# A change to a kernel

A Trainium2 kernel in raw Bass. Each change is traced through the code before it is run; then its result is given, and at the end why.

## The inputs

From the reference program:

~~~python
kernel_name = 'mk_gnn_resnorm_d4_gnn_r8_439c59'
~~~

The reference program's inputs, by name, type and shape:

~~~text
x: float32 [12500, 32]
src: int32 [400000]
dst: int32 [400000]
edge_attr_3: float32 [400000, 3]
edge_weight: float32 [400000]
node_vec1: float32 [12500, 1]
L0_gnn_w: float32 [4, 32, 32]
L0_gnn_fc_w: float32 [1, 64]
L0_gnn_fc_b: float32 [1]
L0_gnn_bias: float32 [32]
L1_gnn_W: float32 [32, 32]
L1_gnn_b: float32 [32]
L2_gnn_w1: float32 [1, 64]
L2_gnn_b1: float32 [64]
L2_gnn_w2: float32 [64, 384]
L2_gnn_b2: float32 [384]
L3_gnn_W1: float32 [32, 64]
L3_gnn_b1: float32 [64]
L3_gnn_W2: float32 [64, 32]
L3_gnn_b2: float32 [32]
~~~

## The kernel

This version passes the check below. Parts that the changes do not touch are left out, as marked.

~~~python
import concourse.bass as bass
import concourse.mybir as mybir
import numpy as np
from contextlib import ExitStack
from math import factorial, pi, sqrt
F32 = mybir.dt.float32
BF16 = mybir.dt.bfloat16
I32 = mybir.dt.int32
U8 = mybir.dt.uint8
ALU = mybir.AluOpType
ACT = mybir.ActivationFunctionType
AX = mybir.AxisListType
P = 128
# ... lines 14 to 22 left out
TE = E // P
HEADS = 4
# ... lines 25 to 29 left out
SLOTS = 4
GPS = 4
TPS = GPS * TILES_PER_GROUP
MAX_GROUPS = (E + W * (GROUP - 1)) // GROUP
ITERS = -(-MAX_GROUPS // (SLOTS * GPS))
STEPS = ITERS * SLOTS
NG = STEPS * GPS
NT = NG * TILES_PER_GROUP
# ... lines 38 to 48 left out
MC = 1 << LOGC
# ... lines 50 to 52 left out
XGPS = 2
# ... lines 54 to 88 left out
CM = HEADS * (F + 1) + 1
# ... lines 90 to 140 left out
def resnorm_gnn_kernel(nc, a, out):
    ctx = ExitStack()
    with ctx:
        def sb(name, shape, dt=F32):
            return ctx.enter_context(nc.sbuf_tensor(name, shape, dt))
        def sem(name):
            return ctx.enter_context(nc.semaphore(name))
        def dram(name, shape):
            return nc.dram_tensor(name, shape, F32, kind="Internal").ap()
# ... lines 150 to 163 left out
        arena = sb("arena", [P, W * CM + W * C0])
        acc = arena[:, 0:W * CM]
        tabx = arena[:, W * CM:W * CM + W * C0].rearrange("p (w c) -> p w c", c=C0)
        srcs = sb("srcs", [P, TE], I32)
        dsts = sb("dsts", [P, TE], I32)
        key_att = sb("key_att", [P, NT], BF16)
# ... lines 170 to 173 left out
        hot = sb("hot", [P, 2, TPS, P])
# ... lines 175 to 201 left out
        iota = sb("iota", [P, P])
        iotaw = iota[:, 0:W]
        ident = sb("ident", [P, P])
        identb = sb("identb", [P, P], BF16)
        ones = sb("ones", [P, P])
        before = sb("before", [P, P])
# ... lines 208 to 242 left out
        hotb = [hot[:, b, :, :].rearrange("p t n -> p (t n)").bitcast(BF16)[:, 0:TPS * P]
                .rearrange("p (t n) -> p t n", n=P) for b in range(2)]
        hotT = sb("hotT", [P, 2, TPS, P], BF16)
# ... lines 246 to 251 left out
        carry = hotT[0:HEADS, :, :, :].rearrange("p b t n -> p (b t n)").bitcast(F32)[:, 0:9 * QROWS]             .rearrange("p (c q) -> p c q", c=9)
        carried = sb("carried", [P, 2, HEADS])
        starts = hot[:, :, :, :].rearrange("p b t n -> p (b t n)").bitcast(BF16)[:, 0:M]
        red = sb("red", [P, 2, TPS, CR])
        am = sb("am", [P, TPS, HEADS])
        zz = sb("zz", [P, 2, TPS, HEADS])
        logit = sb("logit", [P, TPS, HEADS])
        msg = sb("msg", [P, TPS, CM])
# ... lines 260 to 265 left out
        prod = srcs[:, 0:4 * 640].bitcast(F32).rearrange("p (t r k) -> p t r k", t=TPS // 2, k=16)
# ... lines 267 to 271 left out
        w1row = sb("w1row", [9 * TPS, HID + 1])
        w1parts = sb("w1parts", [9 * TPS, 3, HID + 1], BF16)
        row_of = sb("row_of", [9 * TPS, 3, TPS])
        w1sel = sb("w1sel", [9 * TPS, TPS, HID + 1], BF16)
        w1tmp = hotT[0:9 * TPS, :, :, :].rearrange("p b t n -> p (b t n)").bitcast(F32)[:, 0:TPS * (HID + 1)] \
            .rearrange("p (t h) -> p t h", t=TPS)
        b1col = sb("b1col", [HID + 1, 1])
        w2raw = sb("w2raw", [HID + 1, 384])
# ... lines 280 to 287 stand in the diff
        fcw = sb("fcw", [P, 2 * F])
        vrow = sb("vrow", [P, 2, HEADS, F])
        gm = sb("gm", [P, 1, HEADS])
        fcb = sb("fcb", [P, 1])
        bias0 = sb("bias0", [P, F])
        w1T = sb("w1T", [F, F])
        bias1 = sb("bias1", [P, F])
        g3w1 = sb("g3w1", [F, H2])
# ... lines 296 to 305 left out
        def chunk_rows(s, c):
            size = XGPS * CHUNK_EDGES * 3 * c
            return srcs[:, s * size // 2:(s + 1) * size // 2].bitcast(BF16).rearrange("p (g c) -> p g c", g=XGPS)
        hotT_row = [hotT[:, b, :, :].rearrange("p t n -> p (t n)") for b in range(2)]
        yb = hot[:, :, :, :].rearrange("p b t n -> p (b t n)")[:, 0:2 * PW * P].rearrange("p (b w n) -> p b w n", b=2, w=PW)
        yT = srcs[:, 0:2 * PW * P].bitcast(F32).rearrange("p (b w n) -> p b w n", b=2, w=PW)
        hb = msg[:, :, :].rearrange("p t c -> p (t c)")[:, 0:2 * PW * H2].rearrange("p (b w c) -> p b w c", b=2, w=PW)
        hT = dsts[0:H2, 0:2 * PW * P].bitcast(F32).rearrange("p (b w n) -> p b w n", b=2, w=PW)
# ... lines 314 to 319 stand in the diff
        loaded = sem("loaded")
        consts = sem("consts")
        digits_hot = sem("digits_hot")
        digits_used = sem("digits_used")
        digits_kept = sem("digits_kept")
        digits_turned = sem("digits_turned")
        pairs_hot = sem("pairs_hot")
        pairs_used = sem("pairs_used")
# ... lines 328 to 370 left out
        tab_sent = sem("tab_sent")
        pay_in = [sem(f"pay_in{s}") for s in range(SLOTS)]
        nbr_in = [sem(f"nbr_in{s}") for s in range(SLOTS)]
        rec_in = [sem(f"rec_in{s}") for s in range(SLOTS)]
        rec_out = [sem(f"rec_out{s}") for s in range(SLOTS)]
        gat_in = {p_: [sem(f"gat_in{p_}_{s}") for s in range(SLOTS)] for p_ in (0, 3)}
        att_in = [sem(f"att_in{s}") for s in range(SLOTS)]
# ... lines 378 to 383 stand in the diff
        am_ready = sem("am_ready")
        logit_ready = sem("logit_ready")
        prob_ready = sem("prob_ready")
        msg_ready = sem("msg_ready")
        dT_raw = sem("dT_raw")
        dT_ready = sem("dT_ready")
        hid_raw = sem("hid_raw")
# ... lines 391 to 424 left out
        def nbr_count(k, i):
            return (i + (k * ITERS + 1)) * 16
        def gat_count(pas, i):
            return i * (16 * TPS) + 16 * TPS
        PE_ENGINE, DVE_ENGINE, ACT_ENGINE = mybir.EngineType.PE, mybir.EngineType.DVE, mybir.EngineType.Activation
        def group_windows(eng, which, win_tab, n):
            _, (word,) = nc.values_load_multi_w_load_instructions(
                win_tab[0:1, bass.ds(n, 1)], engines=(which,), min_val=0, max_val=(1 << (WIN_BITS * GPS)) - 1,
# ... lines 433 to 447 left out
        def _(sp):
            def load(dst, src):
                sp.dma_start(dst, src).then_inc(loaded, 16)
            sp.dma_start(srcs[:, :], a["src"].rearrange("(p t) -> p t", p=P)).then_inc(keys_in, 16)
            sp.dma_start(dsts[:, :], a["dst"].rearrange("(p t) -> p t", p=P)).then_inc(keys_in, 16)
# ... lines 453 to 473 left out
            def send_table(k, dst, c):
                sp.wait_ge(tab_ready, k + 1)
                view = tabx[:, :, :].rearrange("p w c -> p (w c)")[:, 0:W * c].rearrange("p (w c) -> p w c", c=c)
                sp.dma_start(node_rows(dst), view).then_inc(tab_sent, 16)
            def chunk_number_loads(pas, numbers):
                size = SLOTS * XGPS
                with sp.Fori(0, KEY_ITERS) as i:
                    for r in range(RING):
                        first = i * (RING * size) + r * size
                        sp.to_reg(first)
                        sp.wait_ge(step_done, i * KEYS + (BASE[pas] + (r + 2 - RING) * SLOTS))
                        sp.dma_start(nbx[:, r, :], numbers[:, bass.ds(first, size)]).then_inc(nbx_in[r], 16)
            def spread_moves(k, c, keys, rows):
                rows_v = rows.rearrange("(n p g) c -> p n g c", p=P, g=XGPS)
                keys_v = keys.rearrange("(m b) c -> m (b c)", b=SLOTS)
                def key_load(m, r):
                    sp.dma_start(row_keys_in[r], keys_v[bass.ds(m, 1), :].to_broadcast([P, SLOTS * XGPS * XGROUP])).then_inc(row_key_landed[r], 16)
                def step(i, s, final):
                    n = i * KEYS + s
                    if not final and s % SLOTS == SLOTS - 1:
# ... lines 494 to 496 left out
                    sp.dma_start(rows_v[:, bass.ds(n, 1), :, :],
# ... lines 498 to 501 left out
                with sp.Fori(0, KEY_ITERS - 1) as i:
# ... lines 503 to 506 left out
            def record_round(i, first, final):
                for s in range(SLOTS):
# ... lines 509 to 512 left out
                    if not final:
                        sp.dma_start(nbr[:, s, :], ids_dst[:, bass.ds(i * (SLOTS * TPS) + s * TPS, TPS)]).then_inc(nbr_in[s], 16)
# ... lines 515 to 520 left out
            def edge_round(i, late_store, late_load, first=False, late_step=None):
                for s in range(SLOTS):
# ... lines 523 to 531 left out
                    if first:
                        sp.wait_ge(step_done, BASE[PASS_L2] + s + 1)
                    else:
                        sp.wait_ge(hot_ready, i * SLOTS + (BASE[PASS_L2] + s + 1 - SLOTS))
# ... lines 536 to 550 left out
            def neighbour_load(i, s):
                sp.dma_start(nbr[:, s, :], nbr_src[:, bass.ds(i * (SLOTS * TPS) + s * TPS, TPS)]).then_inc(nbr_in[s], 16)
# ... lines 553 to 594 left out
            for s in range(SLOTS):
                sp.wait_ge(staged_out[s], 16 * ITERS)
# ... lines 597 to 599 left out
        def _(pool):
# ... lines 601 to 616 left out
            g.tensor_copy(identb[:, :], ident[:, :]).then_inc(consts, 1)
# ... lines 618 to 691 left out
            def chunk_gather(k, pas, c, rows):
                for s in range(SLOTS):
                    pool.wait_ge(spread_out[s], 16 * XITERS * (k + 1))
                with pool.Fori(0, KEY_ITERS) as i:
                    for r in range(RING):
                        pool.wait_ge(nbx_in[r], i * 16 + (16 * k * KEY_ITERS + 16))
                        for s in range(SLOTS):
                            pool.wait_ge(sums_ready, i * KEYS + (SUMS_BASE[pas] + r * SLOTS + s + 1 - SLOTS))
# ... lines 700 to 708 left out
            def geometry(n, s, stage, first=False):
# ... lines 710 to 717 left out
                else:
                    pool.wait_ge(geo_ops, n * GEO_OPS + 2)
                    pool.nop(nofuse=True)
                    g.tensor_tensor(g_v[:, b, :, :, 8:16], tA, tB, ALU.subtract).then_inc(geo_ops, 1)
            def radial_gather():
                def step(i, s, gathers, geo, with_late=False, first_late=False):
                    n = i * SLOTS + s
                    s1, s2 = (s + 1) % SLOTS, (s + 2) % SLOTS
                    if gathers:
                        gather_step(PASS_L2, i + (s + 2) // SLOTS, s2, False, range(0, TPS // 2))
# ... lines 728 to 730 left out
                    if gathers:
                        gather_step(PASS_L2, i + (s + 2) // SLOTS, s2, False, range(TPS // 2, TPS))
# ... lines 733 to 740 left out
                with pool.Fori(1, LATE_ROUNDS) as i:
                    for s in range(SLOTS):
                        step(i, s, True, True, True)
                with pool.Fori(LATE_ROUNDS, ITERS - 1) as i:
                    for s in range(SLOTS):
                        step(i, s, True, True)
                for s in range(SLOTS):
                    step(ITERS - 1, s, s < SLOTS - 2, s < SLOTS - 1)
# ... lines 749 to 757 left out
        def _(act):
            s_ = nc.scalar
            roots = [0]
            def root(dst, src):
                roots[0] += 1
                act.wait_ge(sq_in, roots[0])
                s_.activation(dst, src, ACT.Sqrt).then_inc(sq_out, 1)
            act.sem_inc(step_done, SLOTS)
# ... lines 766 to 770 left out
            with nc.allow_non_contiguous_dma(reason="one key per row"):
# ... lines 772 to 784 left out
            def hold(part, log, first, ahead=1):
                set_count[0] += ahead
                act.wait_ge(operand_set, set_count[0])
                s_.copy(sort_held(part, log, first), first).then_inc(operand_held, 1)
# ... lines 789 to 825 left out
            for s in range(SLOTS):
                act.wait_ge(adst_out[s], 16 * ITERS)
# ... lines 828 to 831 left out
            for s in range(SLOTS):
                act.wait_ge(staged_out[s], 16 * ITERS)
            act.wait_ge(seg_stored, 16)
            def attention_loads(i, s):
                tiles = bass.ds(i * (SLOTS * TPS) + s * TPS, TPS)
                act.wait_ge(step_done, i * SLOTS + (BASE[PASS_ATT] + s + 1))
                act.dma_start(gat[:, s, :, :], staged_v[:, tiles, :]).then_inc(att_in[s], 16)
                act.dma_start(emax[:, s, :, :].rearrange("p t h -> p (t h)"),
                              max_tiles[:, bass.ds(i * (SLOTS * TPS * HEADS) + s * TPS * HEADS, TPS * HEADS)]).then_inc(att_in[s], 16)
            def attention_transposes(n, s):
                act.wait_ge(tp_done, n + 1)
# ... lines 843 to 861 stand in the diff
                attention_step(ITERS - 1, s, True)
            def spread_rows(k, c, keys, rows):
                c3 = 3 * c
                rows_v = rows.rearrange("(n p g) c -> p n g c", p=P, g=XGPS)
                keys_v = keys.rearrange("(m b) c -> m (b c)", b=SLOTS)
                def key_load(m, r):
                    act.dma_start(row_keys_in[r], keys_v[bass.ds(m, 1), :].to_broadcast([P, SLOTS * XGPS * XGROUP])).then_inc(row_key_landed[r], 16)
                def step(i, s, first, final):
# ... lines 870 to 874 left out
                    if k:
                        s_.copy(chunk_rows(slot, c), banks[:, 2 * (s % 2):2 * (s % 2) + 2, 0:CHUNK_EDGES * c3]).then_inc(spread_read, 1)
                        return
                    s_.copy(chunk_rows(slot, c)[:, 0, :], bank[2 * (s % 2)][:, 0:CHUNK_EDGES * c3]).then_inc(spread_read, 1)
                    act.wait_ge(spread_read, n + (k * XSTEPS + 3))
                    act.wait_ge(spread_half, n + 1)
                    act.dma_start(rows_v[:, bass.ds(n, 1), :, :],
                                  chunk_rows(slot, c).rearrange("p (a g) c -> p a g c", a=1)).then_inc(spread_out[slot], 16)
                    if not final and s % SLOTS == SLOTS - 1:
# ... lines 884 to 890 left out
                with act.Fori(1, KEY_ITERS - 1) as i:
# ... lines 892 to 895 left out
            def project(k, m, second):
                with act.Fori(0, BATCHES // 2) as j:
                    for b in range(2):
                        act.wait_ge(yT_raw, j * 2 + (k * BATCHES + b + 1))
                        s_.copy(yT[0:m, b, :, :].rearrange("p w n -> p (w n)"), turned[b][0:m, :]).then_inc(yT_ready, 1)
                    if second:
                        for b in range(2):
                            act.wait_ge(hT_raw, j * 2 + (b + 1))
                            s_.copy(hT[:, b, :, :].rearrange("p w n -> p (w n)"), turned[b][0:H2, :]).then_inc(hT_ready, 1)
# ... lines 905 to 911 left out
            def weight_parts(i, s):
                act.wait_ge(pay_in[s], pay_count(PASS_L2, i))
                three = payv(s, PASS_L2).rearrange("p t c -> p (t c)").bitcast(BF16).rearrange("p (t c) -> p t c", c=2 * REC)[:, :, 4:7]
                s_.copy(wparts[:, s % 2, :, :].rearrange("p (k a) t -> p k a t", a=3),
                        three.rearrange("p t (k a) -> p k a t", a=1).to_broadcast([P, 3, 3, TPS])).then_inc(parts_made, 1)
            def keep_sums(n, q, win):
                act.wait_ge(acc_summed, n * GPS + (q + 1))
                s_.copy(acc[:, bass.ds(win * C2, C2)], bank[0][:, q * C2:(q + 1) * C2]).then_inc(acc_kept, 1)
            def step_kept(n):
                act.wait_ge(acc_kept, n * GPS + (GPS + 1))
                act.sem_inc(step_done, 1)
            def radial_round(i, s, first, final):
                n = i * SLOTS + s
                b = s % 2
                wins = None if first else group_windows(act, ACT_ENGINE, win_dst, n - 2)
                act.wait_ge(dT_raw, n + 1)
                s_.copy(dT[:, :], bank[7][0:9 * TPS, 0:P // 2].bitcast(BF16)).then_inc(dT_ready, 1)
                if not final:
# ... lines 930 to 935 left out
                s_.copy(rx[:, b, :, 0:3], payv(s, PASS_L2)[:, :, 4:7])
                s_.copy(rx[:, b, :, 3:5], payv(s, PASS_L2)[:, :, 4:6])
                s_.copy(fT[:, b, :, 0:3, :], fv1)
                s_.copy(fT[:, b, :, 3:5, :], fv1[:, :, 0:2, :]).then_inc(geo_ready, 1)
                s_.copy(g_v[:, b, :, :, 0:8], fv1)
                s_.copy(g_s[:, b, :, 0:8], fv[:, :, 0:8]).then_inc(geo_ready, 1)
                if not first:
                    for q in range(GPS - 1):
                        keep_sums(n - 2, q, wins[q])
                act.wait_ge(hid_raw, n + 1)
                for c in range(2):
                    last = s_.activation(hid[:, b, 4 * c:4 * c + 4, :].rearrange("p t n -> p (t n)"),
                                         bank[5 + c][0:HID + 1, :], ACT.Relu, bias=b1col[:, :])
                last.then_inc(hid_ready, 1)
                if not first:
                    keep_sums(n - 2, 3, wins[3])
                for t in range(TPS):
                    last = s_.activation(hot[:, b, t, :], iota[:, :], ACT.Abs, bias=payv(s, PASS_L2)[:, t, 0:1], scale=-1.0)
# ... lines 954 to 957 left out
                s_.activation(hot[:, b, :, :], hot[:, b, :, :], ACT.Relu, bias=ones[:, 0:1], scale=-1.0).then_inc(hot_ready, 1)
            def last_sums(n):
                wins = group_windows(act, ACT_ENGINE, win_dst, n)
                for q in range(GPS):
                    keep_sums(n, q, wins[q])
# ... lines 963 to 967 left out
            with act.Fori(1, ITERS - 1) as i:
                for s in range(SLOTS):
                    radial_round(i, s, False, False)
            for s in range(SLOTS):
                radial_round(ITERS - 1, s, False, s == SLOTS - 1)
# ... lines 973 to 981 left out
        def _(pe):
            t_ = nc.tensor
            pe.wait_ge(consts, 1)
            def pair_counts():
                def step(n, b, tiles, first=False, last=False):
                    pe.wait_ge(pairs_hot, n + 1)
                    for t in range(tiles):
                        mm = t_.matmul(bank[0][0:W, 0:W], pair_hot[b][0][:, t, :], pair_hot[b][1][:, t, :],
# ... lines 990 to 994 left out
                with pe.Fori(0, (full - 1) // 2) as i:
# ... lines 996 to 999 left out
                t_.transpose(bank[1][0:W, 0:W], pairs[0], ident[0:W, 0:W]).then_inc(pairs_turned, 1)
            def source_counts():
                def step(n, b, first=False, last=False):
                    pe.wait_ge(digits_hot, n + 1)
                    for g_ in range(DSTEP):
                        mm = t_.matmul(bank[0][0:HIGH * DIGITS, 0:DIGITS * DIGITS],
# ... lines 1006 to 1010 left out
                with pe.Fori(0, (DSTEPS - 1) // 2 - 1) as i:
# ... lines 1012 to 1016 left out
                t_.matmul(bank[1][0:HIGH * DIGITS, 0:DIGITS], high_same[0:HIGH * DIGITS, :], digit_sum[0:HIGH * DIGITS, :],
                          start=True, stop=True).then_inc(digits_turned, 1)
            def window_tables(turn, lo, hi):
                pe.wait_ge(grouped, turn)
                t_.matmul(bank[2][0:W, 0:hi - lo], before[0:W, 0:W], wcount[0:W, lo:hi], start=True, stop=True).then_inc(ended, 1)
                pe.wait_ge(compared, turn)
                b = 0
                for k in range(lo, hi):
                    parts = gge[k].shape[1] // (P * 3)
                    q = gge[k].shape[1] // parts
                    for part in range(parts):
                        last = t_.matmul(bank[b][0:1, 0:q], ones[0:W, 0:1], gge[k][0:W, part * q:(part + 1) * q],
# ... lines 1029 to 1032 left out
            def sort_turns(k, first, second, log, rows, spacing):
                n = k * (TURNS + 2)
                half_blocks = (1 << log) // (2 * P)
                def turn(n, of):
                    for half in range(2):
                        pe.wait_ge(sorted_in, n + half + 1)
                        for b in range(half * half_blocks, (half + 1) * half_blocks):
                            last = t_.transpose(flat[:, b * P:(b + 1) * P], of[:, b * P:(b + 1) * P], ident[:, :])
# ... lines 1041 to 1053 left out
                for half in range(2):
                    pe.wait_ge(sorted_in, n + half + 1)
                    for b in range(half * half_blocks, (half + 1) * half_blocks):
                        lo = b // spacing * (spacing * P) + b % spacing
                        last = t_.transpose(flat[:, b * P:b * P + rows], cur[0:rows, lo:lo + (P - 1) * spacing + 1:spacing],
                                            ident[0:rows, 0:rows])
# ... lines 1060 to 1069 left out
            def segment_turns():
                size = QROWS * TILES_PER_GROUP * HEADS
                pe.wait_ge(seg_loaded, 16)
                for n, k in enumerate(reversed(range(BLOCKS))):
                    if n >= 4:
                        pe.wait_ge(seg_taken, n - 3)
                    for c in range(TILES_PER_GROUP * HEADS):
                        lo = n % 4 * 1024 + c * P
                        at = k * size + c
                        last = t_.transpose(flat[0:QROWS, lo:lo + P], arena[:, at:at + (QROWS - 1) * 8 + 1:8], ident[:, :])
                    last.then_inc(seg_turned, 1)
                pe.wait_ge(ends_made, 1)
                for c in range(4):
                    last = t_.transpose(bank[0][0:HEADS, c * P:c * P + QROWS], ends4[0:QROWS, c, :], ident[0:QROWS, 0:QROWS])
                last.then_inc(ends_turned, 1)
                pe.wait_ge(ends_made, 2)
                for c in range(2):
                    last = t_.transpose(bank[1][0:QROWS, c * HEADS:(c + 1) * HEADS], carry[:, 7 + c, :], ident[0:HEADS, 0:HEADS])
                last.then_inc(ends_turned, 1)
                pe.wait_ge(seg_taken, BLOCKS + 1)
                for k in range(BLOCKS):
                    if k >= 4:
                        pe.wait_ge(seg_taken, BLOCKS + 1 + k - 3)
                    for j in range(TILES_PER_GROUP):
                        for h in range(HEADS):
                            lo = k % 4 * 1024 + j * 512 + h * QROWS
                            at = k * (HEADS * GROUP) + h * GROUP + j
                            last = t_.transpose(flat[:, lo:lo + QROWS], arena[0:QROWS, at:at + (P - 1) * 2 + 1:2],
                                                ident[0:QROWS, 0:QROWS])
                    last.then_inc(seg_turned, 1)
            segment_turns()
            def group_sums(hots, rows, where, groups):
                tiles = TPS // groups
                for q in range(groups):
                    for h in range(tiles):
                        t = q * tiles + h
                        last = t_.matmul(where(q), hots[:, t, :], rows(t), start=(h == 0), stop=(h == tiles - 1))
                last.then_inc(sums_ready, 1)
# ... lines 1108 to 1114 stand in the diff
                pe.wait_ge(hotT_ready, n + 1)
                flat = nodesp[:, :, :, :].rearrange("p w k c -> p (w k c)")
                for t in range(TPS):
                    last = t_.matmul(bank[6][:, 12 * t:12 * t + 12], hotT[:, s % 2, t, :],
# ... lines 1119 to 1126 stand in the diff
                if more:
                    att_transposes(n + 1, (s + 1) % SLOTS)
                if not first:
                    att_sums(n - 1, (s - 1) % SLOTS)
                if more:
                    att_nodes(n + 1, (s + 1) % SLOTS)
            att_transposes(0, 0)
            att_nodes(0, 0)
            for s in range(SLOTS):
                att_step(0, s, s == 0, True)
            with pe.Fori(1, ITERS - 1) as i:
                for s in range(SLOTS):
                    att_step(i, s, False, True)
            for s in range(SLOTS):
                att_step(ITERS - 1, s, False, s < SLOTS - 1)
            att_sums(STEPS - 1, SLOTS - 1)
            def project(k, m, w_, mo, second):
                with pe.Fori(0, BATCHES // 2) as j:
                    for b in range(2):
                        pe.wait_ge(y_ready, j * 2 + (k * BATCHES + b + 1))
                        pe.nop(nofuse=True)
                        for w in range(PW):
                            last = t_.transpose(turned[b][0:m, w * P:(w + 1) * P], yb[:, b, w, 0:m], ident[:, :])
                        last.then_inc(yT_raw, 1)
                    for b in range(2):
                        pe.wait_ge(yT_ready, j * 2 + (k * BATCHES + b + 1))
                        for w in range(PW):
                            last = t_.matmul(bank[4 + b][:, w * mo:(w + 1) * mo], yT[0:m, b, w, :], w_, start=True, stop=True)
                        last.then_inc(z_ready, 1)
                    if second is not None:
                        for b in range(2):
                            pe.wait_ge(h_ready, j * 2 + (b + 1))
                            pe.nop(nofuse=True)
                            for w in range(PW):
                                last = t_.transpose(turned[b][0:H2, w * P:(w + 1) * P], hb[:, b, w, :], ident[:, :])
                            last.then_inc(hT_raw, 1)
                        for b in range(2):
                            pe.wait_ge(hT_ready, j * 2 + (b + 1))
                            for w in range(PW):
                                last = t_.matmul(bank[6 + b][:, w * F:(w + 1) * F], hT[:, b, w, :], second, start=True, stop=True)
                            last.then_inc(z_ready, 1)
            def spread_rows(k, c, win_tab):
                c3 = 3 * c
                tabs = acc[:, 0:W * c3 // 2].bitcast(BF16)
                with pe.Fori(0, XITERS) as i:
                    for s in range(SLOTS):
# ... lines 1173 to 1175 left out
                        wins = pair[s % 2 * XGPS:(s % 2 + 1) * XGPS]
                        pe.wait_ge(spread_hot, n + (k * XSTEPS + SLOTS + 1))
                        pe.wait_ge(spread_read, n + (k * XSTEPS + 1))
                        for q in range(XGPS):
                            for j in range(CHUNK_EDGES):
                                last = t_.matmul(bank[2 * (s % 2) + q][:, j * c3:(j + 1) * c3],
                                                 hotT_row[s % 2][:, q * XGROUP + j:(q + 1) * XGROUP:CHUNK_EDGES],
                                                 tabs[:, bass.ds(wins[q] * c3, c3)], start=True, stop=True)
                        last.then_inc(spread_raw, 1)
            def collect_rows(k, c, base):
                c3 = 3 * c
                with pe.Fori(0, XITERS) as i:
                    for s in range(SLOTS):
                        pe.wait_ge(hot_ready, i * SLOTS + (base + s + 1))
                        pe.wait_ge(chunks_in[s], i * 32 + (32 * k * XITERS + 32))
                        rows = chunk_rows(s, c)
                        group_sums(hotb[s % 2],
# ... lines 1193 to 1198 left out
            def weight_rows(n, s):
                pe.wait_ge(parts_made, n + 1)
                pe.nop(nofuse=True)
                t_.transpose(bank[7][0:9 * TPS, 0:P // 2].bitcast(BF16),
                             wparts[:, s % 2, :, :].rearrange("p k t -> p (k t)"), identb[:, :]).then_inc(dT_raw, 1)
            def hidden(n, half):
                pe.wait_ge(dT_ready, n + 1)
                for t in range(4 * half, 4 * half + 4):
                    last = t_.matmul(bank[5 + t // 4][0:HID + 1, (t % 4) * P:(t % 4 + 1) * P],
# ... lines 1208 to 1210 left out
            def radial_sums(n, s, q, win):
                where = bank[0][:, q * C2:(q + 1) * C2]
                if q == 0:
                    pe.wait_ge(hot_ready, n + (BASE[PASS_L2] + 1))
# ... lines 1215 to 1217 left out
                t_.matmul(where, ident[:, :], acc[:, bass.ds(win * C2, C2)], start=True, stop=False)
                for t in range(TILES_PER_GROUP * q, TILES_PER_GROUP * (q + 1)):
                    last = t_.matmul(where, hot[:, s % 2, t, :], red[:, s % 2, t, 8:CR], start=False,
                                     stop=t == TILES_PER_GROUP * (q + 1) - 1)
                last.then_inc(acc_summed, 1)
            def radial_step(i, s, first, more):
                n = i * SLOTS + s
                wins = None if first else group_windows(pe, PE_ENGINE, win_dst, n - 1)
                for p in range(TPS // 2):
# ... lines 1227 to 1229 left out
                    for h in range(2):
                        last = t_.matmul(bank[1 + 2 * (p % 2) + h][:, 0:384], hid_rows[:, s % 2, 2 * p + h, :], w2rows[:, :],
                                         start=True, stop=True)
                    last.then_inc(r_ready, 1)
                    if more and p == 0:
                        weight_rows(n + 1, (s + 1) % SLOTS)
                    if more and p == 2:
                        hidden(n + 1, 0)
                    if not first and p > 0:
                        radial_sums(n - 1, (s - 1) % SLOTS, p - 1, wins[p - 1])
                    if more and p == 3:
                        hidden(n + 1, 1)
                    if not first and p == 3:
                        radial_sums(n - 1, (s - 1) % SLOTS, 3, wins[3])
# ... lines 1244 to 1249 left out
            with pe.Fori(1, ITERS - 1) as i:
                for s in range(SLOTS):
                    radial_step(i, s, False, True)
            for s in range(SLOTS):
                radial_step(ITERS - 1, s, False, s < SLOTS - 1)
            wins = group_windows(pe, PE_ENGINE, win_dst, STEPS - 1)
            for q in range(GPS):
                radial_sums(STEPS - 1, SLOTS - 1, q, wins[q])
# ... lines 1258 to 1263 left out
        def _(dve):
# ... lines 1265 to 1287 left out
            v.memset(msg[:, :, CM - 1:CM], 1.0).then_inc(fill_set, 1)
# ... lines 1289 to 1312 left out
            def source_counts():
# ... lines 1314 to 1324 left out
                def step(n, b):
# ... lines 1326 to 1332 left out
                    v.tensor_tensor(
# ... lines 1334 to 1336 left out
                        ALU.is_equal).then_inc(digits_hot, 1)
# ... lines 1338 to 1481 left out
            def chunk_keys(k, cur):
                n_ = M // CHUNK_EDGES
                first = cur.bitcast(I32)[:, 0:M:CHUNK_EDGES]
                key, tmp = chunkA[:, 0:n_].bitcast(I32), chunkA[:, n_:MC].bitcast(I32)
# ... lines 1486 to 1641 left out
            def source_list():
# ... lines 1643 to 1662 left out
                v.tensor_copy(gm[:, 0, 0:1], iota[:, 0:1]).then_inc(listed, 1)
# ... lines 1664 to 1673 left out
            def id_list():
                key = sortA[:, 0:TE].bitcast(I32)
# ... lines 1676 to 1689 left out
            def edge_list(k, ends, others, key_tab, numbers):
# ... lines 1691 to 1701 left out
                v.tensor_copy(gm[:, 0, 0:1], iota[:, 0:1]).then_inc(row_keys_made, 1)
# ... lines 1703 to 1722 left out
            for h in range(HEADS):
# ... lines 1724 to 1730 left out
                v.tensor_copy(gm[:, 0, 0:1], iota[:, 0:1]).then_inc(whr_used, 1)
# ... lines 1732 to 1743 left out
            for k in range(PARTS):
# ... lines 1745 to 1770 left out
                v.tensor_copy(gm[:, 0, 0:1], iota[:, 0:1]).then_inc(chunk_made, 1)
# ... lines 1772 to 1792 left out
            edge_list(0, srcs, dsts, key_src, from_src)
            edge_list(1, dsts, srcs, key_dst, from_dst)
            dve.wait_ge(row_keys_sent, 32)
            dve.sem_inc(row_keys_made, 1)
            def segment_max():
# ... lines 1798 to 1834 left out
                v.tensor_copy(gm[:, 0, 0:1], iota[:, 0:1]).then_inc(ends_made, 1)
# ... lines 1836 to 1860 left out
                v.tensor_copy(gm[:, 0, 0:1], iota[:, 0:1]).then_inc(seg_taken, 1)
# ... lines 1862 to 1869 left out
                v.tensor_copy(gm[:, 0, 0:1], iota[:, 0:1]).then_inc(seg_done, 1)
# ... lines 1871 to 1873 left out
            def steps(step):
                with dve.Fori(0, XITERS - 1) as i:
                    for s in range(SLOTS):
                        step(i, s, True)
                for s in range(SLOTS):
                    step(XITERS - 1, s, s < SLOTS - 1)
            def after(i, s):
                return i + (s + 1) // SLOTS, (s + 1) % SLOTS
            lanes_p = bank[7][:, 0:P]
            def place_lanes():
# ... lines 1884 to 1889 stand in the diff
                                       key.rearrange("p (t a) -> p t a", a=1).to_broadcast([P, TPS, P]),
                                       ALU.is_equal)
            def add_sums(wins, c, where, base, n):
                dve.drain()
                dve.wait_ge(sums_ready, n + (base + 1))
                for q, win in enumerate(wins):
                    if q:
                        dve.drain()
                    dst = acc[:, bass.ds(win * c, c)]
                    last = v.tensor_tensor(dst, dst, where(q), ALU.add)
                last.then_inc(step_done, 1)
# ... lines 1901 to 1904 left out
            v.tensor_tensor(nodeam[:, :, :], nodeam[:, :, :], nodesp[:, :, 0, :], ALU.subtract)
            dve.drain()
            v.tensor_copy(nodesp[:, :, 1, :], nodeam[:, :, :])
            dve.drain()
            v.tensor_tensor(nodesp[:, :, 2, :], nodeam[:, :, :], nodesp[:, :, 1, :], ALU.subtract)
            dve.wait_ge(seg_stored, 16)
            v.memset(acc[:, :], 0.0)
            dve.drain()
            def att_sums(n, s, wins):
# ... lines 1914 to 1940 stand in the diff
                v.tensor_tensor(msg[:, :, 0:CM - 1].rearrange("p t (h c) -> p t h c", h=HEADS),
# ... lines 1942 to 1950 stand in the diff
                for s in range(SLOTS):
                    att_step(i, s, 2, True)
            for s in range(SLOTS):
                att_step(ITERS - 1, s, 2, s < SLOTS - 2)
            for s in range(SLOTS - 2, SLOTS):
                att_sums(STEPS - SLOTS + s, s, windows(win_att, STEPS - SLOTS + s))
            dve.drain()
            def spread_rows(k, c):
# ... lines 1959 to 1964 left out
                v.tensor_tensor(rest, tab(c), parts[:, :, 0, :], ALU.subtract)
# ... lines 1966 to 1968 left out
                v.tensor_tensor(parts[:, :, 2, :], rest, parts[:, :, 1, :], ALU.subtract)
                dve.drain()
                def row_hot(i, s):
# ... lines 1972 to 1974 left out
                    v.tensor_scalar(hotT_row[s % 2], row_key_in[s], lanes[:, 0:1], None, ALU.is_equal).then_inc(spread_hot, 1)
# ... lines 1976 to 1981 left out
                if k:
                    with dve.Fori(0, KEY_ITERS) as i:
                        for s in range(KEYS):
                            row_hot(i, s)
                else:
# ... lines 1987 to 1990 left out
                    with dve.Fori(1, KEY_ITERS) as i:
# ... lines 1992 to 1999 left out
            def collect_rows(c, key_tab, win_tab, base):
                c3 = 3 * c
                pair = []
                def step(i, s, more):
                    n = i * SLOTS + s
                    if more:
                        i1, s1 = after(i, s)
                        one_hot(key_tab, i1, s1, hotb[s1 % 2]).then_inc(hot_ready, 1)
# ... lines 2008 to 2010 left out
                place_lanes()
                one_hot(key_tab, 0, 0, hotb[0]).then_inc(hot_ready, 1)
# ... lines 2013 to 2020 left out
            def project(k, make_y, take_z, take_h=None):
                zs = BATCHES * k
                with dve.Fori(0, BATCHES // 2) as j:
# ... lines 2024 to 2037 left out
            def batch(flat, w, c):
                return flat[:, bass.ds(w * c, PW * c)]
# ... lines 2040 to 2046 left out
            def layernorm():
# ... lines 2048 to 2052 left out
                v.tensor_tensor(x[:, :, :], x[:, :, :], each(st1[:, :], F), ALU.subtract)
# ... lines 2054 to 2063 left out
            a0 = accv(CM)
            sums = a0[:, :, 0:CM - 1].rearrange("p w (h c) -> p w h c", h=HEADS)[:, :, :, F]
            v.tensor_scalar(asrc[:, :, :], sums, 0.0, None, ALU.is_equal)
# ... lines 2067 to 2070 left out
            v.tensor_copy(dis[:, :], a0[:, :, CM - 1])
# ... lines 2072 to 2219 left out
            v.tensor_copy(gm[:, 0, 0:1], iota[:, 0:1]).then_inc(tab_ready, 1)
# ... lines 2221 to 2223 left out
def kernel(**inputs):
# ... lines 2225 to 2230 left out
    for name in _INS:
        arr = _np.asarray(inputs[name])
        key = name
        if name == 'L1_gnn_W':
            arr, key = arr.T, 'L1_WT'
        arr = _np.ascontiguousarray(arr)
        arrays[f"in_{key}"] = arr
        args[key] = nc.dram_tensor(f"in_{key}", arr.shape, _mybir.dt.from_np(arr.dtype), kind="ExternalInput").ap()
# ... lines 2239 to 2242 left out
~~~

## The check

Each version is built for the chip and then run in the instruction-level simulator with its race detector on. The run must end, and the outputs must be finite and agree with the reference within bounds. A version can fail by a data race, a semaphore race, a deadlock, NaN or inf, wrong values, a read of memory that it has not written, or a refusal by the build. The simulator fills memory that was never written with NaN and refuses most reads of bytes that still belong to an earlier tile. The race detector takes semaphore waits and drains, with what follows from them, as order. Queue order serves between TensorE's matmuls and transposes, except in the row-tile case below; on another engine it does not order a compute instruction's write after an earlier compute instruction's read, whatever the distance. It also counts as data races, when nothing orders them, two engines on one PSUM bank and 32-partition quadrant, reads included; two matmuls from different row tiles of one tiling mode into one bank and quadrant; and two Pool instructions in which different Q7 cores both read or both write the same 16 partitions, the cores being counted from each operand's start partition. A wait on an engine's compute instruction covers its earlier compute instructions. Most reads of SBUF or PSUM bytes last written under another tensor's name are refused, padding included.

## Change 1, to the kernel above

~~~diff
--- before.py
+++ after.py
@@ -280,8 +280,8 @@
         w2rows = sb("w2rows", [P, 384])
         w2p = w2rows[0:HID + 1, :]
         w2t = sb("w2t", [HID + 1, 64])
-        hot4 = [hot[:, b, :, :] for b in range(2)] + [
-            srcs[:, b * TPS * P:(b + 1) * TPS * P].bitcast(F32).rearrange("p (t n) -> p t n", n=P) for b in range(2)]
+        hot_pairs = [srcs[:, b * TPS * P // 2:(b + 1) * TPS * P // 2].bitcast(BF16).rearrange("p (t n q) -> p t n q", n=P, q=2)
+                     for b in range(SLOTS)]
         wh = sb("wh", [P, F])
         whr = tabx[:, :, :].rearrange("p w c -> p (w c)")[:, 0:F * F].rearrange("p (f o) -> p f o", o=F)
         vtmp = tabx[:, :, :].rearrange("p w c -> p (w c)")[:, F * F:2 * F * F].rearrange("p (f o) -> p f o", o=F)
@@ -314,6 +314,7 @@
         banks = ctx.enter_context(nc.psum_tensor("banks", [P, 8, 512], F32))
         flat = banks[:, :, :].rearrange("p k n -> p (k n)")
         bank = [banks[:, b, :] for b in range(8)]
+        lane_pairs = bank[7][:, 0:P].bitcast(BF16).rearrange("p (n q) -> p n q", q=2)
         prob = bank[7][:, P:P + TPS * HEADS].rearrange("p (t h) -> p t h", t=TPS)
         turned = [banks[:, 2 * b:2 * b + 2, :].rearrange("p k n -> p (k n)")[:, 0:PW * P] for b in range(2)]
         keys_in = sem("keys_in")
@@ -378,6 +379,7 @@
         staged_out = [sem(f"staged_out{s}") for s in range(SLOTS)]
         step_done = sem("step_done")
         hot_ready = sem("hot_ready")
+        hot_wide = sem("hot_wide")
         sums_ready = sem("sums_ready")
         tp_done = sem("tp_done")
         hotT_ready = sem("hotT_ready")
@@ -843,19 +845,31 @@
                 for b in range(2):
                     last = s_.copy(hotT[:, s % 2, 4 * b:4 * b + 4, :].rearrange("p t n -> p (t n)"), bank[4 + b])
                 last.then_inc(hotT_ready, 1)
-            def attention_step(i, s, final):
+            def widen(n, s, behind):
+                act.wait_ge(hot_ready, n + 1)
+                if behind:
+                    act.wait_ge(sums_ready, n - 1)
+                s_.copy(hot[:, s % 2, :, :].rearrange("p (t q) n -> p t q n", q=2),
+                        hot_pairs[s % SLOTS].rearrange("p t n q -> p t q n")).then_inc(hot_wide, 1)
+            def attention_step(i, s, final, behind=True):
                 n = i * SLOTS + s
+                more = not (final and s == SLOTS - 1)
+                if more:
+                    act.wait_ge(am_ready, n + 1)
+                    attention_transposes(n + 1, s + 1)
                 act.wait_ge(logit_ready, n + 1)
                 s_.activation(prob[:, :, :], logit[:, :, :], ACT.Exp).then_inc(prob_ready, 1)
-                if not (final and s == SLOTS - 1):
-                    act.wait_ge(am_ready, n + 1)
-                    attention_transposes(n + 1, s + 1)
+                if more:
+                    widen(n + 1, s + 1, behind)
                 if not (final and s >= 2):
                     attention_loads(i + (s + 2) // SLOTS, (s + 2) % SLOTS)
             attention_loads(0, 0)
             attention_loads(0, 1)
             attention_transposes(0, 0)
-            with act.Fori(0, ITERS - 1) as i:
+            widen(0, 0, False)
+            for s in range(SLOTS):
+                attention_step(0, s, False, s > 0)
+            with act.Fori(1, ITERS - 1) as i:
                 for s in range(SLOTS):
                     attention_step(i, s, False)
             for s in range(SLOTS):
@@ -1108,7 +1122,8 @@
             def att_transposes(n, s):
                 pe.wait_ge(hot_ready, n + 1)
                 for t in range(TPS):
-                    last = t_.transpose(bank[4 + t // 4][:, (t % 4) * P:(t % 4 + 1) * P], hot4[s][:, t, :], ident[:, :])
+                    last = t_.matmul(bank[4 + t // 4][:, (t % 4) * P:(t % 4 + 1) * P], hot_pairs[s][:, t // 2, :, t % 2],
+                                     identb[:, :], start=True, stop=True)
                 last.then_inc(tp_done, 1)
             def att_nodes(n, s):
                 wins = group_windows(pe, PE_ENGINE, win_att, n)
@@ -1119,8 +1134,9 @@
                                      flat[:, bass.ds(wins[t // TILES_PER_GROUP] * 12, 12)], start=True, stop=True)
                 last.then_inc(am_ready, 1)
             def att_sums(n, s):
+                pe.wait_ge(hot_wide, n + 1)
                 pe.wait_ge(msg_ready, n + 1)
-                group_sums(hot4[s], lambda t: msg[:, t, :],
+                group_sums(hot[:, s % 2, :, :], lambda t: msg[:, t, :],
                            lambda q: bank[2 * (s % 2) + q // 2][:, (q % 2) * CM:(q % 2 + 1) * CM], GPS)
             def att_step(i, s, first, more):
                 n = i * SLOTS + s
@@ -1884,6 +1900,19 @@
                 dve.drain()
                 v.tensor_copy(lanes_p, iota[:, :])
                 dve.drain()
+            def place_lane_pairs():
+                staged_pairs = hot[:, 0, 0, :]
+                dve.drain()
+                v.tensor_copy(staged_pairs.bitcast(BF16).rearrange("p (n q) -> p n q", q=2),
+                              iota[:, :].rearrange("p (n a) -> p n a", a=1).to_broadcast([P, P, 2]))
+                dve.drain()
+                v.tensor_copy(bank[7][:, 0:P], staged_pairs)
+                dve.drain()
+            def one_hot_pairs(i, s):
+                key = key_att[:, bass.ds(i * (SLOTS * TPS) + s * TPS, TPS)]
+                return v.tensor_tensor(hot_pairs[s], lane_pairs.rearrange("p (a n) q -> p a n q", a=1).to_broadcast([P, TPS // 2, P, 2]),
+                                       key.rearrange("p (t a q) -> p t a q", a=1, q=2).to_broadcast([P, TPS // 2, P, 2]),
+                                       ALU.is_equal)
             def one_hot(key_tab, i, s, dst):
                 key = key_tab[:, bass.ds(i * (SLOTS * TPS) + s * TPS, TPS)]
                 return v.tensor_tensor(dst, lanes_p.rearrange("p (a n) -> p a n", a=1).to_broadcast([P, TPS, P]),
@@ -1914,27 +1943,35 @@
                 add_sums(wins, CM, lambda q: bank[2 * (s % 2) + q // 2][:, (q % 2) * CM:(q % 2 + 1) * CM], 0, n)
             def att_step(i, s, behind, more):
                 n = i * SLOTS + s
-                if more:
-                    s2 = (s + 2) % SLOTS
-                    one_hot(key_att, i + (s + 2) // SLOTS, s2, hot4[s2]).then_inc(hot_ready, 1)
                 if behind == 2:
                     wins = windows(win_att, n - 2)
+                def add(q):
+                    dst = acc[:, bass.ds(wins[q] * CM, CM)]
+                    return v.tensor_tensor(dst, dst, bank[2 * (s % 2) + q // 2][:, (q % 2) * CM:(q % 2 + 1) * CM], ALU.add)
                 dve.wait_ge(am_ready, n + 1)
                 v.tensor_reduce(am[:, :, :], bank[6][:, 0:12 * TPS].rearrange("p (t k c) -> p t c k", k=3, c=HEADS),
                                 AX.X, ALU.add)
+                if behind == 2:
+                    dve.wait_ge(sums_ready, n - 1)
+                    add(0)
                 dve.drain()
                 dve.wait_ge(att_in[s], i * 32 + 32)
                 v.tensor_tensor(zz[:, 0, :, :], am[:, :, :], gat[:, s, :, F + 1:C0], ALU.add)
                 v.tensor_tensor(zz[:, 1, :, :], am[:, :, :], emax[:, s, :, :], ALU.add)
+                if behind == 2:
+                    add(1)
                 dve.drain()
                 both = zz[:, :, :, :].rearrange("p a t h -> p (a t h)")
                 v.scalar_tensor_tensor(both, both, 0.2, both, ALU.mult, ALU.max)
-                dve.drain()
-                v.tensor_tensor(logit[:, :, :], zz[:, 0, :, :], zz[:, 1, :, :], ALU.subtract)
-                dve.drain()
-                v.tensor_scalar(logit[:, :, :], logit[:, :, :], 0.0, None, ALU.min).then_inc(logit_ready, 1)
                 if behind == 2:
-                    att_sums(n - 2, s - 2, wins)
+                    add(2)
+                dve.drain()
+                v.tensor_tensor(logit[:, :, :], zz[:, 0, :, :], zz[:, 1, :, :], ALU.subtract).then_inc(logit_ready, 1)
+                if behind == 2:
+                    add(3).then_inc(step_done, 1)
+                if more:
+                    one_hot_pairs(i + (s + 2) // SLOTS, (s + 2) % SLOTS).then_inc(hot_ready, 1)
+                dve.drain()
                 if behind:
                     dve.wait_ge(sums_ready, n)
                 dve.wait_ge(prob_ready, n + 1)
@@ -1942,9 +1979,9 @@
                                 gat[:, s, :, 0:F + 1].rearrange("p t (a c) -> p t a c", a=1).to_broadcast([P, TPS, HEADS, F + 1]),
                                 prob[:, :, :].rearrange("p t (h a) -> p t h a", a=1).to_broadcast([P, TPS, HEADS, F + 1]),
                                 ALU.mult).then_inc(msg_ready, 1)
-            place_lanes()
+            place_lane_pairs()
             for s in range(2):
-                one_hot(key_att, 0, s, hot4[s]).then_inc(hot_ready, 1)
+                one_hot_pairs(0, s).then_inc(hot_ready, 1)
             for s in range(SLOTS):
                 att_step(0, s, min(s, 2), True)
             with dve.Fori(1, ITERS - 1) as i:
~~~

### Trace

1. The hunks in the diff's order.
 - `hot4` (two fp32 slots in `hot`, two in `srcs`) becomes `hot_pairs`, four bf16 slots in `srcs`.
 - `lane_pairs` is a bf16 view of `bank[7][:, 0:P]`; `prob` beside it stays in `bank[7]`.
 - A new semaphore `hot_wide`.
 - ScalarE: a new `widen` (reads `hot_pairs`, writes `hot[:, s % 2]`); `attention_transposes` moves before the exp; the first round is peeled.
 - TensorE: `att_transposes` becomes matmuls against `identb`.
 - TensorE: `att_sums` waits for `hot_wide` and reads `hot[:, s % 2]`.
 - VectorE: `place_lane_pairs` and `one_hot_pairs` are added.
 - VectorE `att_step`: the sums are split into `add(0..3)`, the `min` goes, and the one-hot moves from the top to after `logit_ready`.
 - VectorE set-up: the two first one-hots use the new functions.

2. `hot_pairs` sizes. `TPS` is `GPS * TILES_PER_GROUP`; `segment_turns` and the 4-tile halves give 8. Each slot is 8·128/2 = 512 int32 words, which is 1024 bf16, viewed as t=4, n=128, q=2. Four slots end at word 2048, exactly where the old two fp32 slots ended. Tile t is `[:, t // 2, :, t % 2]`, matching the key's `(t a q)` split with q=2. The layout is consistent.

3. Who writes `lane_pairs`? `staged_pairs` is 128 fp32 words of `hot`, written as 256 bf16 values (n, n), drained, then copied as fp32 to `bank[7][:, 0:P]`, drained again. That is a 4-byte write into PSUM, as the Trainium skill's PSUM page requires of VectorE, and the later bf16 reads are element-aligned. Lane numbers up to 127 are exact in bf16, and each packed pair is zero or a normal fp32 pattern, so the copy keeps it. `one_hot_pairs` takes one PSUM input and one SBUF input, which is within the limit of one tensor from PSUM.

4. `att_transposes`: stationary `hot_pairs[s][:, t // 2, :, t % 2]` is [128, 128] bf16 with step 2; moving is `identb`. The product is the one-hot transposed, in fp32, in banks 4 and 5, four 512-byte blocks each. Values 0 and 1 are exact. `identb` is written on Pool with `consts`; TensorE's single printed wait is `consts` at 1, and the remaining count lines are left out. ScalarE copies the same banks to `hotT` as before.

5. Can `widen` overwrite `hot` too soon? Call `widen(n+1, s+1, behind)`: it waits `hot_ready >= n+2` and `sums_ready >= n`, so sums through step n-1 are done, and that step used the same half (n+1)%2. For n=0, `behind` is False and half 1 has no earlier reader in this pass. At n=1 it waits `sums_ready >= 1`, the sums of step 0, which read half 0. `staged_pairs` precedes the first `hot_ready` on VectorE. Closed.

6. Can `one_hot_pairs` overwrite a slot still read? At step n it writes slot (n+2)%4, last used by step n-2. Its transposes preceded `am_ready`; its widening preceded `att_sums(n-2)` through `hot_wide >= n-1`, and VectorE has waited `sums_ready >= n-1`. Closed by that wait.

7. Deadlock? Take n=2. TensorE `att_step(2)` runs transposes(3), needing `hot_ready >= 4`, given at VectorE step 1. Then sums(1) needs `hot_wide >= 2` (ScalarE step 0) and `msg_ready >= 2` (VectorE step 1). Nodes(3) needs `hotT_ready >= 4`, from ScalarE step 2 after `am_ready >= 3`, which came from TensorE step 1. VectorE step 2 waits `sums_ready >= 1`, then 2, then `prob_ready >= 3`; ScalarE reaches that exp after transposes(3). At step 0 and at the last step (`more` False) the same chain just shortens. No cycle.

8. The adds: `add(q)` reads bank `2 * (s % 2) + q // 2`. Steps n and n-2 share parity, so the banks match. TensorE next writes that pair in `att_sums(n)`, after `msg_ready >= n+1`, which follows the adds. Drains separate adds 0, 1 and 2; 2 and 3 likewise have a drain between. `step_done` still rises once per step. The dropped `min` only removes a clamp of a difference expected to be at most rounding above zero; its value effect is slight.

9. Two bank 7 users during a step. ScalarE: `s_.activation(prob[:, :, :], logit[:, :, :], ACT.Exp)` writes `bank[7]` columns 128 to 159 after `act.wait_ge(logit_ready, n + 1)`. VectorE: `one_hot_pairs(...)` reads `lane_pairs`, `bank[7]` columns 0 to 127. Both span all 128 partitions. Is anything between them? Removed order: the one-hot stood before the `logit_ready` increment, so the exp's wait covered it. New order: `v.tensor_tensor(logit...).then_inc(logit_ready, 1)`, then `add(3)`, then `one_hot_pairs`.

10. Step 0 by hand. The subtract raises `logit_ready` to 1. `behind` is 0, so no add follows; `more` is True, and VectorE issues the one-hot for step 2 straight away, reading `bank[7]`. ScalarE has done transposes(1) or is doing them; it then passes `logit_ready >= 1` and writes `prob` in `bank[7]`. VectorE's `dve.wait_ge(prob_ready, n + 1)` comes after the one-hot, so it does not put the exp first; ScalarE's next wait on this one-hot is a later `widen`, after the exp. Neither side waits for the other.

11. Does different columns save it? The PSUM page says VectorE and ScalarE on one bank and quadrant at once raise `PSUM_COLLISION`, disjoint columns included. The check counts such a pair as a data race, reads included. A middle step, n=8, is the same with `add(3)` in between: unordered. The last two steps have no one-hot and escape, but every earlier step is exposed.

12. Weighing: layout, operands, `widen` and the wait counts hold. The moved one-hot lost the only order against the exp in bank 7. The pair is unordered on every schedule from step 0 on, before any value can be compared, so the forecast is a PSUM bank conflict reported as a data race.

Verdict before the run: it fails with a data race (chance of passing: 4 in 100).

### Result

The version failed with a data race.

~~~text
PsumBankConflict: PSUM bank conflict (core 0): Activation WRITE(banks) and the earlier DVE READ(banks) both use PSUM bank 7, partitions 0-31, and nothing orders them: the earlier instruction is DVE instruction #5687 and engine Activation is only synchronized with DVE instructions through #5686.
Prior Instruction I-21687 : DVE TensorTensor out=[dt.bfloat16@srcs_set+2048:[[6250, 128], [1, 1024]]] in=[dt.bfloat16@banks_set+7168:[[8192, 128], [0, 4], [1, 256]], dt.bfloat16@key_att_set+16:[[3328, 128], [2, 4], [0, 128], [1, 2]]] op=AluOpType.is_equal  update:S[hot_ready]++1
Current Instruction I-5909 : ACT Activation wait:S[logit_ready]>=1 out=[dt.float32@banks_set+3712:[[4096, 128], [1, 32]]] in=[dt.float32@logit_set:[[32, 128], [1, 32]], 0, 1, 0] func=ActivationFunctionType.Exp  update:S[prob_ready]++1
~~~

## Trying a fix

Steps 9 and 10 found it: DVE #5687 reads bank 7 while I-5909 writes `prob` there. `prob` can share `logit`'s SBUF bytes. The same slip sits in bank 6: moving `attention_transposes` before `logit_ready` lets `att_nodes(n + 1)` overtake VectorE's reduce; TensorE needs that wait.

~~~diff
--- before.py
+++ after.py
@@ -316,5 +316,5 @@
         bank = [banks[:, b, :] for b in range(8)]
         lane_pairs = bank[7][:, 0:P].bitcast(BF16).rearrange("p (n q) -> p n q", q=2)
-        prob = bank[7][:, P:P + TPS * HEADS].rearrange("p (t h) -> p t h", t=TPS)
+        prob = logit
         turned = [banks[:, 2 * b:2 * b + 2, :].rearrange("p k n -> p (k n)")[:, 0:PW * P] for b in range(2)]
         keys_in = sem("keys_in")
@@ -1146,4 +1146,5 @@
                     att_sums(n - 1, (s - 1) % SLOTS)
                 if more:
+                    pe.wait_ge(logit_ready, n + 1)
                     att_nodes(n + 1, (s + 1) % SLOTS)
             att_transposes(0, 0)
~~~

The exp leaves bank 7 and works in place. The next subtract into `logit` follows the `prob_ready` wait and drains after the multiply. The new TensorE wait puts the reduce before bank 6 is overwritten; `logit_ready` at n + 1 needs only nodes(n) and sums(n - 2), both issued earlier, so no cycle arises. Space does not grow. The remaining risk is a left-out user of `prob` or another fault hidden so far. Chance of passing: 86 in 100.

The patched version passed the check.

The pass confirms both edits together. It does not prove the `pe.wait_ge(logit_ready, n + 1)` line, which no run tested alone, and the patched version was not run on a chip. The patch cures the fault and keeps the late one-hot and early transposes. The forecast's "needs only nodes(n) and sums(n - 2)" is too narrow: VectorE's step n also follows the `prob_ready` wait of its step n - 1 and needs `att_in`.

## Why change 1 failed

The Trainium skill's PSUM page and the check decide it: VectorE and ScalarE may not use one bank and quadrant at once, reads and disjoint columns included. Before the change the one-hot stood ahead of the `logit_ready` increment, so the exp's wait covered it.

In bank 6 the rule is that a write needs an order after another engine's earlier read. ScalarE used to copy the transposes after its `logit_ready` wait, so `hotT_ready` also showed that the reduce was done.

On a chip, an overlap would raise `PSUM_COLLISION`, and the page reports mostly wrong data for a colliding reader, here the one-hot.

The trace in hindsight. The forecast was right. Steps 9 to 11 decided it, and the message confirms them.

Step 12 is false in "the wait counts hold": a needed wait is missing on bank 6. Step 1 lists the move of `attention_transposes` ahead of the exp, but no step examined what the old place had ordered. The message did not report that race; the patched version closes it with `pe.wait_ge(logit_ready, n + 1)` before `att_nodes(n + 1, ...)`.

The patched version also lacks the clamp, so step 8's guess that dropping `min` is harmless holds in the simulator on the check's inputs. Step 4 rested partly on left-out `consts` counts.

To carry over. When a change moves a PSUM read past a semaphore increment, or a copy ahead of a wait, list every bank the old order protected, and check each other engine's access to that bank and 32-partition quadrant, disjoint columns included.
